# A change to a kernel

A Trainium2 kernel in raw Bass. Each change is traced through the code before it is run; then its result is given, and at the end why.

## The inputs

From the reference program:

~~~python
kernel_name = 'mk_perceiver_d2_seqx_r8_75a08e'
~~~

The reference program's inputs, by name, type and shape:

~~~text
x: float32 [8, 32, 256]
ctx_2048: float32 [8, 512, 256]
mask_BxS2_bk0: bool [8, 512]
L0_xattn_ln_w: float32 [256]
L0_xattn_ln_b: float32 [256]
L0_xattn_wq: float32 [2048, 256]
L0_xattn_wq_scale: float32 []
L0_xattn_q_in_scale: float32 [256]
L0_xattn_wqx: float32 [2048, 256]
L0_xattn_wqx_scale: float32 []
L0_xattn_qx_in_scale: float32 [256]
L0_xattn_wk: float32 [1024, 256]
L0_xattn_wk_scale: float32 []
L0_xattn_k_in_scale: float32 [256]
L0_xattn_wv: float32 [1024, 256]
L0_xattn_wv_scale: float32 []
L0_xattn_v_in_scale: float32 [256]
L0_xattn_w_kv_x: float32 [2048, 256]
L0_xattn_qln_w: float32 [128]
L0_xattn_qln_b: float32 [128]
L0_xattn_kln_w: float32 [128]
L0_xattn_kln_b: float32 [128]
L0_xattn_qxln_w: float32 [128]
L0_xattn_qxln_b: float32 [128]
L0_xattn_kxln_w: float32 [128]
L0_xattn_kxln_b: float32 [128]
L0_xattn_wproj: float32 [256, 4096]
L0_xattn_proj_w_scale: float32 []
L0_xattn_proj_in_scale: float32 []
L0_xattn_proj_smooth: float32 [4096]
L0_attn_Wxproj: float32 [129, 256]
L0_attn_Winproj: float32 [64, 256]
L0_attn_Woutproj: float32 [256, 64]
L0_attn_conv_w: float32 [256, 1, 4]
L0_attn_conv_b: float32 [256]
L0_attn_A_log: float32 [64]
L0_attn_D: float32 [256]
L0_ffn_Wr: float32 [256, 8]
L0_ffn_Wg: float32 [8, 256, 256]
L0_ffn_Wu: float32 [8, 256, 256]
L0_ffn_Wd: float32 [8, 256, 256]
L1_attn_Wq: float32 [256, 256]
L1_attn_Wk: float32 [256, 64]
L1_attn_Wv: float32 [256, 64]
L1_attn_Wo: float32 [256, 256]
L1_ffn_lut: float32 [16]
L1_ffn_gate_idx: int32 [688, 256]
L1_ffn_up_idx: int32 [688, 256]
L1_ffn_down_idx: int32 [256, 688]
~~~

## The kernel

This version passes the check below. Parts that the changes do not touch are left out, as marked.

~~~python
from contextlib import ExitStack
import concourse.bass as bass
from concourse import mybir
fp32 = mybir.dt.float32
fp32r = mybir.dt.float32r
bf16 = mybir.dt.bfloat16
u16 = mybir.dt.uint16
u8 = mybir.dt.uint8
i32 = mybir.dt.int32
ALU = mybir.AluOpType
ACT = mybir.ActivationFunctionType
AX = mybir.AxisListType.X
DS = bass.DynSlice
B, S, C, NK = 8, 32, 256, 512
T = B * S
TT, CT, KT = T // 128, C // 128, NK // 128
G, HPG, D = 8, 2, 128
NH = G * HPG
NCH = 6
VARIANT = [0, 0, 1, 3, 3, 2]
SCALED = [0, 1, 3, 2]
EPS = 1e-5
SSM = 64
NE = 8
INTER, IPAD = 688, 768
IT = IPAD // 128
LUTN = 16
# ... lines 28 to 72 left out
    at, done = {}, []
# ... lines 74 to 81 left out
        at[name] = spot
# ... lines 83 to 89 left out
RING_AT, RING_OWNER = {}, []
# ... lines 91 to 96 left out
def build(nc, io, out):
    ctx = ExitStack()
    with ctx:
        at, words = place()
        size = {name: w for name, w, *_ in WORDS}
        size["A"], at["A"] = size["A_first"] + size["A_last"], at["A_first"]
        def tensor(name, dtype):
            with ExitStack() as stack:
                if at[name]:
                    stack.enter_context(nc.sbuf_tensor(f"below_{name}_{dtype}", [128, at[name]], fp32))
                return stack.enter_context(nc.sbuf_tensor(f"{name}_{dtype}", [128, size[name]], dtype))
# ... lines 108 to 111 left out
        PS = ctx.enter_context(nc.psum_tensor("PS", [128, 4096], fp32))
        def sem(name):
            return ctx.enter_context(nc.semaphore(name))
        def buf(name, *dims, skip=0, dtype=fp32):
            n = 1
            for d in dims:
                n *= d
            wide = {fp32: 1, fp32r: 1, i32: 1, bf16: 2, u8: 4}[dtype]
            v = tensors[name, dtype if dtype == fp32r else fp32][:, skip:skip + -(-n // wide)]
            if dtype not in (fp32, fp32r):
                v = v.bitcast(dtype)
            if len(dims) == 2:
                return v.rearrange("p (a b) -> p a b", a=dims[0])
            if len(dims) == 3:
                return v.rearrange("p (a b c) -> p a b c", a=dims[0], b=dims[1])
            return v
        def bank(n, *dims):
            v = PS[:, n * 512:(n + 1) * 512]
            if len(dims) == 2:
                return v[:, 0:dims[0] * dims[1]].rearrange("p (a b) -> p a b", a=dims[0])
            if len(dims) == 3:
                return v[:, 0:dims[0] * dims[1] * dims[2]].rearrange("p (a b c) -> p a b c", a=dims[0], b=dims[1])
            return v
        consts, vec = buf("consts", NCONST), buf("vec", NVEC)
        def const(name):
            return consts[:, CONST[name]]
        def col(name, i=0):
            return vec[:, COL[name].start + i:COL[name].start + i + 1]
        ident, ones = const("ident"), const("ones")
# ... lines 141 to 148 left out
        st, mv = small(NH, 6), small(NH, 2)
        var, rs0, rs, nt = small(32), small(32), small(32), small(32)
        inv_scale, inv_smooth = small(4 * CT), small(2 * NH)
        amax, asum = small(32), small(32)
        ssq, krs0, krs = small(2, KT, G), small(KT, G), small(2, KT, G)
        kvar, knt, eps = small(KT, G), small(KT, G), small(1)
# ... lines 155 to 162 left out
        mixw, mixt = small(TT, NE), small(TT, NE)
        iota8, wide = small(TT, NE), small(128)
        attends = small(TT)
        assert _at[0] <= 936, _at
        x = buf("x", TT, C)
        h, hT = buf("h", TT, C), buf("hT", CT, T)
# ... lines 169 to 173 left out
        ln_var, ln_rstd, ln_done = sem("ln_var"), sem("ln_rstd"), sem("ln_done")
# ... lines 175 to 213 left out
        def newton(dve, step, r, r0, v, t):
            step(nc.vector.tensor_tensor(t, r0, r0, ALU.mult))
            step(nc.vector.scalar_tensor_tensor(t, t, -0.5, v, ALU.mult, ALU.mult))
            step(nc.vector.scalar_tensor_tensor(r, t, 1.5, r0, ALU.add, ALU.mult))
# ... lines 218 to 228 left out
        def act_rstd(act, step, n, k, src=None, scale=1.0):
            act.wait_ge(ln_var, k + 1)
            step(nc.scalar.activation(rs0[:, 0:n], mv[:, 0:n, 1] if src is None else src, ACT.Ln, scale=scale, bias=eps))
            nc.scalar.activation(rs0[:, 0:n], rs0[:, 0:n], ACT.Exp, scale=-0.5).then_inc(ln_rstd, 1)
# ... lines 233 to 255 left out
        RAW_SLOT = {0: 0, 1: 1, 2: 0, 3: 1, 4: 0}
# ... lines 257 to 279 left out
        lutw = buf("lutw", 3, CT * IPAD)
# ... lines 281 to 292 left out
        def keep_clock(n, nb):
            for _ in range(n):
                nc.tensor.matmul(bank(nb), busy[:, 0:128], busy, start=True, stop=True)
# ... lines 296 to 485 left out
            def step(b, k, prev=True, more=True, next_context=True):
                if more:
                    split_A(act, b + 1)
                if b:
                    for m in range(3):
                        leaf(act, b - 1, m)
                if prev:
                    inverse(b - 1)
                if next_context:
                    split_context(b + 2, k)
                if more:
                    for t in range(KT):
                        squares(b + 1, 1 - k, t)
                    key_rstd(b + 1, 1 - k)
                exponentials(b, k)
# ... lines 501 to 533 left out
        LUT_STEPS = 6
        def leaf(act, k, m):
            if k == 0:
                act.wait_ge(bits_ready, m + 1)
            elif k == 1:
                act.wait_ge(lut_term, m + 1)
            else:
                act.wait_ge(lut_added[m], 16 * (k - 1))
            nc.scalar.activation(lutt[:, m, :], low_bit[:, m, :], ACT.Identity, scale=lut_gap[:, k:k + 1],
                                 bias=col("lut", 2 * k)).then_inc(lut_leaf, 1)
        def term(dve, k, m):
            dve.wait_ge(lut_leaf, 3 * k + m + 1)
            nc.vector.scalar_tensor_tensor(lutt[:, m, :] if k else lutw[:, m, :], idx[:, m, :], float(2 * k),
                                           lutt[:, m, :], ALU.is_equal, ALU.mult).then_inc(lut_term, 1)
# ... lines 548 to 566 left out
        def loop_dve(dve, self_step, quantize_core):
# ... lines 568 to 676 left out
            def read_values(p, hf):
                dve.wait_ge(v_full, 2 * p + hf + 1)
                src = bank(3 if hf else 7, 8, 64)
# ... lines 680 to 682 left out
            def quantize_values(p, hf):
# ... lines 684 to 686 left out
                dst = catx[:, heads, DS(2 * S * p, 2 * S)]
# ... lines 688 to 744 left out
        keysT_all, keys_all = buf("keysT", CT, B, NK), buf("keys", B, KT, C)
        o_ = [0]
        def ssm(*dims):
# ... lines 748 to 756 left out
        wr = buf("ssmw", CT, NE, skip=4 * CT * SSM + C)
        assert o_[0] <= 2 * 2 * CT * T, o_
        wgu = [buf(name, 2, CT * C, skip=2 * k * CT * C) for name in ("gu_a", "gu_b") for k in range(2)]
        wdn = buf("down", NE, CT * C)
        wgu_lo = [buf(name, 2, CT * C, skip=2 * k * CT * C, dtype=fp32r) for name in ("gu_a", "gu_b") for k in range(2)]
        wgu_hi = [buf("gu_hi", 2, CT * C, skip=2 * k * CT * C, dtype=fp32r) for k in range(2)]
# ... lines 763 to 769 stand in the diff
        mask_u8 = buf("maskraw", TT, NK, dtype=u8)
        mask_raw = buf("maskraw", TT, NK // 4, dtype=i32)
        pr = buf("probs", TT, NK)
        pT = buf("probs", TT, KT * 128, skip=TT * NK)
        r_ = [0]
        def rot(*dims):
# ... lines 776 to 781 left out
        wq_r, wk_r, wv_r, wo_r = rot(CT, 512), rot(2 * CT, 128), rot(CT, 256), rot(2, C)
        qr = buf("rotact", 4, T)
        kr, kt2 = buf("rotact", T, skip=2048), buf("rotact", T, skip=2304)
        vr = buf("rotact", TT, 256, skip=2560)
        rs_ = buf("probs", 32, 32)
        rp_ = buf("rotact", 32, 32, skip=3072)
        oT = buf("probs", 2, T, skip=1024)
        sgf, hm = buf("ffn", IT, T), buf("ffn", IT, T, skip=IT * T)
        ld_w = {n: sem("ld_" + n) for n in ("ssm", "keysT", "keys", "mask", "rot")}
        ld_e, ld_down = [sem(f"ld_experts{n}") for n in range(4)], sem("ld_down")
        x_ready, turned, hT_ready, diag_d, hpad_zero = (sem(n) for n in (
# ... lines 793 to 795 left out
        route_full, gap_ready, gap_exp, gu_full, silu_ready, act_ready, down_full, moe_added = (sem(n) for n in (
            "route_full", "gap_ready", "gap_exp", "gu_full", "silu_ready", "act_ready", "down_full", "moe_added"))
        mask_ready, sc_full, sc_shift, sc_exp, pt_full, pt_ready, read_full = (sem(n) for n in (
            "mask_ready", "sc_full", "sc_shift", "sc_exp", "pt_full", "pt_ready", "read_full"))
        qkv_full, rot_ready, v_ready, rsc_full, rsc_shift, rsc_exp, rp_ready, rmix_full, oT_ready, wo_full = (
            sem(n) for n in ("qkv_full", "rot_ready", "v_ready", "rsc_full", "rsc_shift", "rsc_exp", "rp_ready",
                             "rmix_full", "oT_ready", "wo_full"))
# ... lines 803 to 809 stand in the diff
            sp.dma_start(w_ssmo, io["ssm_out"]).then_inc(ld_w["ssm"], 16)
            sp.dma_start(wr, io["router"]).then_inc(ld_w["ssm"], 16)
            sp.wait_ge(kx_full, 64)
            for e in range(4):
                sp.dma_start(wgu[e], io["gate_up"][e]).then_inc(ld_e[e], 16)
            sp.wait_ge(st_full, 32)
            sp.dma_start(wdn, io["down"]).then_inc(ld_down, 16)
            sp.wait_ge(loop_over, 3)
            for j in range(TT):
                for b4 in range(4):
                    sp.dma_start(mask_raw[32 * b4:32 * b4 + 32, j, :],
                                 io["mask"][4 * j + b4:4 * j + b4 + 1, :].broadcast_to([32, NK // 4])).then_inc(ld_w["mask"], 16)
            sp.wait_ge(proj_out, 2)
            for b in range(B):
                sp.dma_start(keysT_all[:, :, b, :], io["ctxT"][b]).then_inc(ld_w["keysT"], 16)
            for b in range(4):
                sp.dma_start(keys_all[:, b, :, :], io["ctx"][b]).then_inc(ld_w["keys"], 16)
            for e in range(4, NE):
# ... lines 828 to 834 stand in the diff
            sp.dma_start(wo_r, io["wo_rot"]).then_inc(ld_w["rot"], 16)
            for j in range(TT):
                sp.wait_ge(x_ready, XC["ffn"] + j)
                sp.dma_start(out[:, j, :], x[:, j, :]).then_inc(stored, 16)
            sp.wait_ge(stored, 16 * TT)
        def tail_pe(pe):
            def turn_norm(k, banks):
                for j in range(TT):
                    pe.wait_ge(ln_done, 2 * k + j)
                    for c in range(CT):
                        last = nc.tensor.transpose(bank(banks[j], CT, 128)[:, c, :], h[:, j, c * 128:c * 128 + 128], ident)
                    last.then_inc(turned, 1)
# ... lines 847 to 874 left out
            turn_norm(2, (6, 3))
            pe.wait_ge(hT_ready, 2)
            o = bank(7, TT, NE)
            for j in range(TT):
                for c in range(CT):
# ... lines 880 to 1022 stand in the diff
                last = nc.scalar.activation(diagD[:, c, :], ident, ACT.Copy, scale=col("ssm_d", c))
            last.then_inc(diag_d, 1)
            act_rstd(act, step, TT, 7)
            step(nc.scalar.activation(negA[0:SSM, :], col("a_log")[0:SSM, :], ACT.Exp))
            step(nc.scalar.activation(negA[0:SSM, :], negA[0:SSM, :], ACT.Copy, scale=-1.0))
# ... lines 1028 to 1030 left out
            nc.scalar.activation(sy, sy, ACT.Ln, bias=ones[0:SSM, 0:1]).then_inc(soft_out, 1)
            act.wait_ge(soft_in, 1)
            nc.scalar.activation(sa, sx, ACT.Exp, scale=negA[0:SSM, :]).then_inc(decay, 1)
            def hi_of_experts(e):
                act.wait_ge(ld_e[e % 4], 16 * (e // 4 + 1))
                if e > 1:
                    act.wait_ge(gu_full, 2 * e - 2)
                nc.scalar.activation(wgu_hi[e % 2], wgu[e % 4], ACT.Copy).then_inc(gu_hi_ready, 1)
            hi_of_experts(0)
            hi_of_experts(1)
            act_rstd(act, step, TT, 8)
            act.wait_ge(hT_ready, 2)
# ... lines 1043 to 1084 stand in the diff
            pool.wait_ge(gu_full, 3)
            step(nc.gpsimd.tensor_copy(mask, mask_u8))
            nc.gpsimd.tensor_scalar(negm, mask, -1.0, 1e30, ALU.add, ALU.mult).then_inc(mask_ready, 1)
            add_terms(pool, LUT_STEPS)
            add_terms(pool, LUT_STEPS + 1)
        def tail_dve(dve, step):
            def norm(k):
                dve.wait_ge(x_ready, k)
                stats(dve, step, TT, [x[:, j, :] for j in range(TT)], 6 + k)
                for j in range(TT):
                    nc.vector.tensor_scalar(h[:, j, :], x[:, j, :], mv[:, j, 0:1], rs[:, j:j + 1],
                                            ALU.subtract, ALU.mult).then_inc(ln_done, 1)
            def read_turned(k, banks):
                for j in range(TT):
                    dve.wait_ge(turned, 2 * k - 1 + j)
                    last = nc.vector.tensor_copy(hT[:, :, j * 128:j * 128 + 128], bank(banks[j], CT, 128))
                last.then_inc(hT_ready, 1)
# ... lines 1102 to 1137 left out
            step(nc.vector.memset(sa.rearrange("p (b s) -> p b s", b=B)[:, :, 0:1], 0.0))
            step(nc.vector.tensor_tensor_scan(sy, sa, su, 0.0, ALU.mult, ALU.add))
            nc.vector.tensor_tensor(sz, sy, bank(2)[0:SSM, T:2 * T], ALU.mult).then_inc(hm_ready, 1)
            def lo_of_experts(e):
# ... lines 1142 to 1154 stand in the diff
            step(nc.vector.tensor_copy(logit, bank(7, TT, NE)))
            def over(a):
                return a.unsqueeze(2).broadcast_to([128, TT, NE])
# ... lines 1158 to 1165 left out
            nc.vector.tensor_tensor(gate2[:, 1, :], top[:, 1, :], top[:, 0, :], ALU.subtract).then_inc(gap_ready, 1)
            dve.wait_ge(gap_exp, 1)
            step(nc.vector.tensor_scalar(gate2[:, 1, :], gate2[:, 0, :], 1.0, None, ALU.add))
            step(nc.vector.reciprocal(prob[:, 0, :], gate2[:, 1, :]))
            step(nc.vector.tensor_tensor(prob[:, 1, :], prob[:, 0, :], gate2[:, 0, :], ALU.mult))
# ... lines 1171 to 1276 stand in the diff
            sp.dma_start(x, io["x"]).then_inc(ld_x, 16)
            sp.dma_start(vec, io["vectors"]).then_inc(ld_const, 16)
            sp.dma_start(consts, io["consts"]).then_inc(ld_const, 16)
# ... lines 1280 to 1315 left out
        def _(pe):
# ... lines 1317 to 1366 left out
            def scores_core(n):
# ... lines 1368 to 1375 left out
                for g in range(4):
                    for j in range(TT):
                        for b4 in range(4):
                            q0, t0, c0 = 32 * b4, 128 * j + 32 * b4, (2 * g + j) * 64
# ... lines 1380 to 1382 left out
            def mix_core(n):
# ... lines 1384 to 1389 left out
                for g in range(4):
                    for j in range(TT):
                        for b4 in range(4):
                            q0, c0 = 32 * b4, (2 * g + j) * 64
# ... lines 1394 to 1417 left out
        def _(act):
# ... lines 1419 to 1426 left out
            def read_chunk(n, quarters=range(4)):
                for q in quarters:
# ... lines 1429 to 1436 left out
                    dst = v if n == 5 else raw[RAW_SLOT[n]]
# ... lines 1438 to 1663 left out
    cos, sin = np.cos(ang), np.sin(ang)
    sin = sin * np.where(d % 2 == 0, -1.0, 1.0)[:, None]
    mixed = np.where((np.arange(128) % 32 < 16)[:, None], cos, sin)
# ... lines 1667 to 1715 left out
~~~

## The check

Each version is built for the chip and then run in the instruction-level simulator with its race detector on. The run must end, and the outputs must be finite and agree with the reference within bounds. A version can fail by a data race, a semaphore race, a deadlock, NaN or inf, wrong values, a read of memory that it has not written, or a refusal by the build. The simulator fills memory that was never written with NaN and refuses most reads of bytes that still belong to an earlier tile.

## Change 1, to the kernel above

~~~diff
--- before.py
+++ after.py
@@ -763,7 +763,7 @@
         hT_hi, hT_lo = buf("hT_hi", CT, T, dtype=fp32r), buf("hT_lo", CT, T, dtype=fp32r)
         hT_hi_ready, hT_split, gu_hi_ready, gu_split = (sem(n) for n in (
             "hT_hi_ready", "hT_split", "gu_hi_ready", "gu_split"))
-        sg = [buf("moe", CT * T, skip=2 * k * CT * T) for k in range(2)]
+        sg = [buf("moe", CT, T, skip=2 * k * CT * T) for k in range(2)]
         am = [buf("moe", CT, T, skip=(2 * k + 1) * CT * T) for k in range(2)]
         mask = buf("mask", TT, NK)
         negm = buf("mask", TT, NK, skip=TT * NK)
@@ -803,7 +803,19 @@
         ffn_full, ffn_silu, ffn_ready, ffn_out, stored = (sem(n) for n in (
             "ffn_full", "ffn_silu", "ffn_ready", "ffn_out", "stored"))
         oT_ready_act, pt_ready_act = sem("oT_ready_act"), sem("pt_ready_act")
-        XC = {"proj": 1, "ssm": 2, "moe": 3, "read": 4, "rot": 5, "ffn": 6}
+        XC = {"proj": 1, "ssm": 2, "moe": 3, "read": 5, "rot": 7, "ffn": 9}
+        ITEMS = [(e, (0, 1)) for e in range(NE - 2)] + [(e, (j,)) for j in range(TT) for e in (NE - 2, NE - 1)]
+        def tokens(halves):
+            return slice(128 * halves[0], 128 * halves[-1] + 128)
+        def same_place(n):
+            return n - 2 if n < 8 else n - 4
+        def gate_bank(n):
+            return {8: 6, 9: 0}.get(n, 2 * (n % 2))
+        TURNED = {(3, 0): 2, (3, 1): 3, (4, 0): 4, (4, 1): 5, (5, 0): 3, (5, 1): 5}
+        SCORED, PROBED, READ, KEYED, ASKED, VALUED = (6, 7), (0, 1), (2, 3), (6, 1), (7, 2), (0, 3)
+        MATCHED, MIXED, PROJECTED = (4, 5), (6, 7, 0, 4), (1, 2)
+        HIDDEN, SUMMED = ((6, 7, 0, 4), (1, 2, 3, 5)), (6, 7)
+        FFN_PARTS = ((0, 4), (4, 6))
         def tail_sync(sp):
             sp.wait_ge(st_full, 28)
             sp.dma_start(w_ssm, io["ssm_in"]).then_inc(ld_w["ssm"], 16)
@@ -828,7 +840,7 @@
                 sp.wait_ge(gu_full, 2 * (e - 4) + 2)
                 sp.dma_start(wgu[e - 4], io["gate_up"][e]).then_inc(ld_e[e - 4], 16)
                 sp.dma_start(keys_all[:, e, :, :], io["ctx"][e]).then_inc(ld_w["keys"], 16)
-            sp.wait_ge(x_ready, XC["moe"])
+            sp.wait_ge(x_ready, XC["moe"] + 1)
             sp.dma_start(wq_r, io["wq_rot"]).then_inc(ld_w["rot"], 16)
             sp.dma_start(wk_r.rearrange("p (a c) n -> p a c n", a=2), io["wk_rot"]).then_inc(ld_w["rot"], 16)
             sp.dma_start(wv_r, io["wv_rot"]).then_inc(ld_w["rot"], 16)
@@ -880,143 +892,176 @@
                     last = nc.tensor.matmul(o[:, j, :], hT[:, c, j * 128:j * 128 + 128], wr[:, c, :],
                                             start=c == 0, stop=c == CT - 1)
             last.then_inc(route_full, 1)
-            def gate_up(e, k):
+            def gate_up(n):
+                e, halves = ITEMS[n]
+                k, t = n % 2, tokens(halves)
                 pe.wait_ge(gu_split, e + 1)
-                if e > 1:
-                    pe.wait_ge(act_ready, e - 1)
+                if n > 1:
+                    pe.wait_ge(act_ready, 7 if n == 9 else n - 1)
                 for i in range(2):
-                    o = bank(2 * k + i, CT, T)
+                    o = bank(gate_bank(n) + i, CT, T)
                     for m in range(CT):
                         for c in range(CT):
                             w = slice(c * C + m * 128, c * C + m * 128 + 128)
-                            nc.tensor.matmul(o[:, m, :], wgu_hi[k][:, i, w], hT_hi[:, c, :], start=c == 0, stop=False)
-                            nc.tensor.matmul(o[:, m, :], wgu_hi[k][:, i, w], hT_lo[:, c, :], start=False, stop=False)
-                            last = nc.tensor.matmul(o[:, m, :], wgu_lo[e % 4][:, i, w], hT_hi[:, c, :],
+                            nc.tensor.matmul(o[:, m, t], wgu_hi[k][:, i, w], hT_hi[:, c, t], start=c == 0, stop=False)
+                            nc.tensor.matmul(o[:, m, t], wgu_hi[k][:, i, w], hT_lo[:, c, t], start=False, stop=False)
+                            last = nc.tensor.matmul(o[:, m, t], wgu_lo[e % 4][:, i, w], hT_hi[:, c, t],
                                                     start=False, stop=c == CT - 1)
                     last.then_inc(gu_full, 1)
-            def down(e, k):
-                pe.wait_ge(act_ready, e + 1)
-                if e:
-                    pe.wait_ge(moe_added, e)
+            def down(n):
+                e, halves = ITEMS[n]
+                k = n % 2
+                pe.wait_ge(act_ready, n + 1)
+                if n:
+                    pe.wait_ge(moe_added, n)
                 o = bank(4 + k, TT, C)
-                for j in range(TT):
+                for j in halves:
                     for m in range(CT):
                         last = nc.tensor.matmul(o[:, j, :], am[k][:, m, j * 128:j * 128 + 128],
                                                 wdn[:, e, m * C:(m + 1) * C], start=m == 0, stop=m == CT - 1)
                 last.then_inc(down_full, 1)
             pe.wait_ge(hT_split, 1)
-            gate_up(0, 0)
-            gate_up(1, 1)
+            gate_up(0)
+            gate_up(1)
             pe.wait_ge(ld_down, 16)
-            down(0, 0)
-            for e in range(2, NE):
-                gate_up(e, e % 2)
-                down(e - 1, (e - 1) % 2)
-            down(7, 1)
-            keep_clock(20, 6)
-            turn_norm(3, (6, 3))
-            pe.wait_ge(hT_ready, 3)
-            pe.wait_ge(ld_w["keysT"], 16 * B)
-            for j in range(TT):
+            down(0)
+            for n in range(2, 7):
+                gate_up(n)
+                down(n - 1)
+            gate_up(7)
+            gate_up(8)
+            down(6)
+            gate_up(9)
+            down(7)
+            down(8)
+            down(9)
+            def turn_half(k, j):
+                pe.wait_ge(ln_done, 2 * k + j)
+                for c in range(CT):
+                    last = nc.tensor.transpose(bank(TURNED[k, j], CT, 128)[:, c, :], h[:, j, c * 128:c * 128 + 128], ident)
+                last.then_inc(turned, 1)
+            def read_scores(j):
+                pe.wait_ge(hT_ready, 3 + j)
                 for c in range(CT):
                     for b in range(4 * j, 4 * j + 4):
                         q0 = 32 * (b % 4)
-                        last = nc.tensor.matmul(bank(j)[q0:q0 + 32, :], hT[:, c, b * S:b * S + S], keysT_all[:, c, b, :],
+                        last = nc.tensor.matmul(bank(SCORED[j])[q0:q0 + 32, :], hT[:, c, b * S:b * S + S], keysT_all[:, c, b, :],
                                                 start=c == 0, stop=c == CT - 1, skip_group_check=True)
                 last.then_inc(sc_full, 1)
-            pe.wait_ge(ld_w["keys"], 16 * B)
-            for j in range(TT):
+            def turn_probs(j):
                 pe.wait_ge(sc_exp, j + 1)
                 for t in range(KT):
-                    last = nc.tensor.transpose(bank(2 + j, KT, 128)[:, t, :], pr[:, j, t * 128:t * 128 + 128], ident)
+                    last = nc.tensor.transpose(bank(PROBED[j], KT, 128)[:, t, :], pr[:, j, t * 128:t * 128 + 128], ident)
                 last.then_inc(pt_full, 1)
-            for j in range(TT):
-                pe.wait_ge(pt_ready_act if j else pt_ready, 1)
+            def read_mix(j):
+                pe.wait_ge(pt_ready_act, j + 1)
                 for t in range(KT):
                     for b in range(4 * j, 4 * j + 4):
                         q0 = 32 * (b % 4)
-                        last = nc.tensor.matmul(bank(4 + j)[q0:q0 + 32, 0:C], pT[:, j, t * 128 + q0:t * 128 + q0 + 32],
+                        last = nc.tensor.matmul(bank(READ[j])[q0:q0 + 32, 0:C], pT[:, j, t * 128 + q0:t * 128 + q0 + 32],
                                                 keys_all[:, b, t, :], start=t == 0, stop=t == KT - 1,
                                                 skip_group_check=True)
-            last.then_inc(read_full, 1)
-            keep_clock(16, 6)
-            turn_norm(4, (6, 7))
-            pe.wait_ge(hT_ready, 4)
-            pe.wait_ge(ld_w["rot"], 64)
-            for i in range(3):
-                o = bank(i, 2, T)
+                last.then_inc(read_full, 1)
+            turn_half(3, 0)
+            pe.wait_ge(ld_w["keysT"], 16 * B)
+            read_scores(0)
+            turn_half(3, 1)
+            read_scores(1)
+            turn_probs(0)
+            pe.wait_ge(ld_w["keys"], 16 * B)
+            pe.wait_ge(moe_added, 11)
+            read_mix(0)
+            turn_probs(1)
+            read_mix(1)
+            def rotary_inputs(j):
+                t = slice(128 * j, 128 * j + 128)
+                pe.wait_ge(hT_ready, 5 + j)
                 for a in range(2):
                     for c in range(CT):
-                        w = wk_r[:, a * CT + c, :] if i == 0 else wq_r[:, c, (2 * i + a - 2) * 128:(2 * i + a - 1) * 128]
-                        last = nc.tensor.matmul(o[:, a, :], w, hT[:, c, :], start=c == 0, stop=c == CT - 1)
+                        last = nc.tensor.matmul(bank(KEYED[j], 4, 128)[:, a, :], wk_r[:, a * CT + c, :], hT[:, c, t],
+                                                start=c == 0, stop=c == CT - 1)
                 last.then_inc(qkv_full, 1)
-            o = bank(5, TT, 256)
-            for j in range(TT):
+                for a in range(4):
+                    for c in range(CT):
+                        last = nc.tensor.matmul(bank(ASKED[j], 4, 128)[:, a, :], wq_r[:, c, a * 128:(a + 1) * 128],
+                                                hT[:, c, t], start=c == 0, stop=c == CT - 1)
+                last.then_inc(qkv_full, 1)
                 for c in range(CT):
-                    last = nc.tensor.matmul(o[:, j, :], hT[:, c, j * 128:j * 128 + 128], wv_r[:, c, :],
+                    last = nc.tensor.matmul(bank(VALUED[j])[:, 0:256], hT[:, c, t], wv_r[:, c, :],
                                             start=c == 0, stop=c == CT - 1)
-            last.then_inc(qkv_full, 1)
-            pe.wait_ge(rot_ready, 1)
-            for g in range(4):
-                for b in range(B):
-                    q0 = 32 * (b % 4)
-                    last = nc.tensor.matmul(bank(g)[q0:q0 + 32, (b // 4) * 128:(b // 4) * 128 + 128],
-                                            kr[32 * g:32 * g + 32, b * S:b * S + S],
-                                            qr[32 * g:32 * g + 32, :, b * S:b * S + S], start=True, stop=True)
-                if g % 2:
-                    last.then_inc(rsc_full, 1)
-            pe.wait_ge(v_ready, 1)
-            keep_clock(28, 6)
-            rpv = rs_.rearrange("p (g j h a) q -> p g j a h q", g=4, j=TT, h=2)
-            for half in range(2):
-                pe.wait_ge(rp_ready, half + 1)
+                last.then_inc(qkv_full, 1)
+            def rotary_scores(j):
+                pe.wait_ge(rot_ready, j + 1)
+                for g in range(4):
+                    for b in range(4 * j, 4 * j + 4):
+                        q0 = 32 * (b % 4)
+                        last = nc.tensor.matmul(bank(MATCHED[j])[q0:q0 + 32, g * 128:g * 128 + 128],
+                                                kr[32 * g:32 * g + 32, b * S:b * S + S],
+                                                qr[32 * g:32 * g + 32, :, b * S:b * S + S], start=True, stop=True)
+                last.then_inc(rsc_full, 1)
+            def rotary_mix(j):
+                rpv = rs_.rearrange("p (j g h a) q -> p g j a h q", g=4, j=TT, h=2)
+                pe.wait_ge(v_ready, j + 1)
+                pe.wait_ge(rp_ready, j + 1)
+                if j:
+                    pe.wait_ge(oT_ready_act, 1)
                 for b4 in range(4):
                     q0 = 32 * b4
-                    for j in range(TT):
-                        for g in (2 * half, 2 * half + 1):
-                            for a in range(2):
-                                last = nc.tensor.matmul(bank(4 + b4)[32 * g:32 * g + 32, j * 64:j * 64 + 64],
-                                                        vr[q0:q0 + 32, j, 128 * a + 32 * g:128 * a + 32 * g + 32],
-                                                        rpv[q0:q0 + 32, g, j, a], start=a == 0, stop=a == 1)
-            last.then_inc(rmix_full, 1)
-            pe.wait_ge(oT_ready, 1)
-            pe.wait_ge(oT_ready_act, 1)
-            o = bank(0, TT, C)
-            for j in range(TT):
+                    for g in range(4):
+                        for a in range(2):
+                            last = nc.tensor.matmul(bank(MIXED[b4])[32 * g:32 * g + 32, 0:64],
+                                                    vr[q0:q0 + 32, j, 128 * a + 32 * g:128 * a + 32 * g + 32],
+                                                    rpv[q0:q0 + 32, g, j, a], start=a == 0, stop=a == 1)
+                last.then_inc(rmix_full, 1)
+            def rotary_out(j):
+                pe.wait_ge(oT_ready_act, j + 1)
                 for h2 in range(2):
-                    last = nc.tensor.matmul(o[:, j, :], oT[:, h2, j * 128:j * 128 + 128], wo_r[:, h2, :],
+                    last = nc.tensor.matmul(bank(PROJECTED[j])[:, 0:C], oT[:, h2, j * 128:j * 128 + 128], wo_r[:, h2, :],
                                             start=h2 == 0, stop=h2 == 1)
-            last.then_inc(wo_full, 1)
-            keep_clock(14, 6)
-            turn_norm(5, (6, 7))
-            pe.wait_ge(hT_ready, 5)
+                last.then_inc(wo_full, 1)
+            turn_half(4, 0)
+            pe.wait_ge(sc_shift, 2)
+            pe.wait_ge(ld_w["rot"], 64)
+            rotary_inputs(0)
+            turn_half(4, 1)
+            rotary_scores(0)
+            rotary_inputs(1)
+            rotary_scores(1)
+            keep_clock(7, 1)
+            rotary_mix(0)
+            rotary_out(0)
+            keep_clock(7, 2)
+            rotary_mix(1)
+            def ffn_in(j):
+                t = slice(128 * j, 128 * j + 128)
+                pe.wait_ge(hT_ready, 7 + j)
+                for p, (i0, i1) in enumerate(FFN_PARTS):
+                    for m in range(2):
+                        o = bank(HIDDEN[j][2 * p + m], 4, 128)
+                        for i in range(i0, i1):
+                            for c in range(CT):
+                                w0 = c * IPAD + i * 128
+                                last = nc.tensor.matmul(o[:, i - i0, :], lutw[:, m, w0:w0 + 128], hT[:, c, t],
+                                                        start=c == 0, stop=c == CT - 1)
+                        last.then_inc(ffn_full, 1)
+            def ffn_down(j):
+                for i in range(IT):
+                    if i in (0, 4):
+                        pe.wait_ge(ffn_ready, 2 * j + i // 4 + 1)
+                    last = nc.tensor.matmul(bank(SUMMED[j])[:, 0:C], hm[:, i, j * 128:j * 128 + 128],
+                                            lutw[:, 2, i * C:(i + 1) * C], start=i == 0, stop=i == IT - 1)
+                last.then_inc(ffn_out, 1)
+            turn_half(5, 0)
+            rotary_out(1)
+            pe.wait_ge(rsc_shift, 2)
             for m in range(2):
                 pe.wait_ge(lut_added[m], 16 * (LUTN // 2 - 1))
-            for i in range(IT // 2):
-                for m in range(2):
-                    o = bank(2 * i + m, 2, T)
-                    for a in range(2):
-                        for c in range(CT):
-                            w0 = c * IPAD + (2 * i + a) * 128
-                            last = nc.tensor.matmul(o[:, a, :], lutw[:, m, w0:w0 + 128], hT[:, c, :],
-                                                    start=c == 0, stop=c == CT - 1)
-                    last.then_inc(ffn_full, 1)
+            ffn_in(0)
+            turn_half(5, 1)
+            ffn_in(1)
             pe.wait_ge(lut_added[2], 16 * (LUTN // 2 - 1))
-            for j in range(TT):
-                o = bank(6 + j, TT, C)
-                for i in range(IT):
-                    if j == 0 and i % 2 == 0:
-                        pe.wait_ge(ffn_ready, i // 2 + 1)
-                    last = nc.tensor.matmul(o[:, j, :], hm[:, i, j * 128:j * 128 + 128],
-                                            lutw[:, 2, i * C:(i + 1) * C], start=i == 0, stop=i == IT - 1)
-                last.then_inc(ffn_out, 1)
-        def turn_heads(copy, quadrants, done):
-            for b4 in quadrants:
-                src = bank(4 + b4, TT, 2, S)
-                dst = oT.rearrange("p a (j q) -> p j a q", j=TT)[:, :, :, 32 * b4:32 * b4 + 32]
-                for j in range(TT):
-                    last = copy(dst[:, j], src[:, j])
-            last.then_inc(done, 1)
+            ffn_down(0)
+            ffn_down(1)
         def tail_act(act, step):
             act.wait_ge(loop_over, 3)
             for c in range(CT):
@@ -1043,42 +1088,66 @@
             nc.scalar.activation(hT_hi, hT, ACT.Copy).then_inc(hT_hi_ready, 1)
             act.wait_ge(gap_ready, 1)
             nc.scalar.activation(gate2[:, 0, :], gate2[:, 1, :], ACT.Exp).then_inc(gap_exp, 1)
-            def silu(e, k):
-                act.wait_ge(gu_full, 2 * e + 1)
-                if e > 1:
-                    act.wait_ge(act_ready, e - 1)
-                nc.scalar.activation(sg[k], bank(2 * k), ACT.Silu).then_inc(silu_ready, 1)
+            def silu(n):
+                k, t = n % 2, tokens(ITEMS[n][1])
+                act.wait_ge(gu_full, 2 * n + 1)
+                if n > 1:
+                    act.wait_ge(act_ready, same_place(n) + 1)
+                nc.scalar.activation(sg[k][:, :, t], bank(gate_bank(n), CT, T)[:, :, t], ACT.Silu).then_inc(silu_ready, 1)
             nc.scalar.preload_act_table(ACT.Silu)
-            silu(0, 0)
-            hi_of_experts(2)
-            for e in range(1, NE):
-                silu(e, e % 2)
-                if e + 2 < NE:
-                    hi_of_experts(e + 2)
-                if 4 <= e <= 6:
-                    leaf(act, LUTN // 2 - 1, e - 4)
+            for n in range(len(ITEMS)):
+                silu(n)
+                if n + 2 < NE:
+                    hi_of_experts(n + 2)
+                if 4 <= n <= 6:
+                    leaf(act, LUTN // 2 - 1, n - 4)
             nc.scalar.preload_act_table_set("natural_log_exp_and_others")
-            act_rstd(act, step, TT, 9)
-            for j in range(TT):
+            def half_rstd(k, j):
+                act.wait_ge(ln_var, 2 * k + 4 + j)
+                step(nc.scalar.activation(rs0[:, j:j + 1], mv[:, j, 1:2], ACT.Ln, bias=eps))
+                nc.scalar.activation(rs0[:, j:j + 1], rs0[:, j:j + 1], ACT.Exp, scale=-0.5).then_inc(ln_rstd, 1)
+            def read_exponentials(j):
                 act.wait_ge(sc_shift, j + 1)
                 nc.scalar.activation(pr[:, j, :], pr[:, j, :], ACT.Exp, bias=amax[:, j:j + 1],
                                      accum_out=asum[:, j:j + 1]).then_inc(sc_exp, 1)
-            act.wait_ge(pt_full, 2)
-            nc.scalar.activation(pT[:, 1, :], bank(3), ACT.Copy).then_inc(pt_ready_act, 1)
-            act_rstd(act, step, TT, 10)
-            act.wait_ge(qkv_full, 4)
-            nc.scalar.activation(vr, bank(5, TT, 256), ACT.Copy).then_inc(v_ready, 1)
-            for half in range(2):
-                act.wait_ge(rsc_shift, half + 1)
-                r = rs_[:, 16 * half:16 * half + 16, :]
+            def copy_probs(j):
+                act.wait_ge(pt_full, j + 1)
+                nc.scalar.activation(pT[:, j, :], bank(PROBED[j]), ACT.Copy).then_inc(pt_ready_act, 1)
+            def copy_values(j):
+                act.wait_ge(qkv_full, 3 * j + 3)
+                nc.scalar.activation(vr[:, j, :], bank(VALUED[j])[:, 0:256], ACT.Copy).then_inc(v_ready, 1)
+            def rotary_exponentials(j):
+                act.wait_ge(rsc_shift, j + 1)
+                r = rs_[:, 16 * j:16 * j + 16, :]
                 nc.scalar.activation(r, r, ACT.Exp, scale=0.25).then_inc(rsc_exp, 1)
-            act.wait_ge(rmix_full, 1)
-            turn_heads(nc.scalar.copy, (2, 3), oT_ready_act)
-            act_rstd(act, step, TT, 11)
+            def turn_heads(j):
+                act.wait_ge(rmix_full, j + 1)
+                for b4 in range(4):
+                    last = nc.scalar.copy(oT[:, :, 128 * j + 32 * b4:128 * j + 32 * b4 + 32], bank(MIXED[b4], 8, 2, S)[:, 0])
+                last.then_inc(oT_ready_act, 1)
+            half_rstd(3, 0)
+            half_rstd(3, 1)
+            read_exponentials(0)
+            copy_probs(0)
+            read_exponentials(1)
+            copy_probs(1)
+            half_rstd(4, 0)
+            half_rstd(4, 1)
+            copy_values(0)
+            rotary_exponentials(0)
+            copy_values(1)
+            rotary_exponentials(1)
+            turn_heads(0)
+            half_rstd(5, 0)
+            turn_heads(1)
+            half_rstd(5, 1)
             nc.scalar.preload_act_table(ACT.Silu)
-            for i in range(IT // 2):
-                act.wait_ge(ffn_full, 2 * i + 1)
-                nc.scalar.activation(sgf[:, 2 * i:2 * i + 2, :], bank(2 * i, 2, T), ACT.Silu).then_inc(ffn_silu, 1)
+            for j in range(TT):
+                t = slice(128 * j, 128 * j + 128)
+                for p, (i0, i1) in enumerate(FFN_PARTS):
+                    act.wait_ge(ffn_full, 4 * j + 2 * p + 1)
+                    nc.scalar.activation(sgf[:, i0:i1, t], bank(HIDDEN[j][2 * p], 4, 128)[:, 0:i1 - i0, :], ACT.Silu)\
+                        .then_inc(ffn_silu, 1)
         def tail_pool(pool, step):
             pool.wait_ge(ld_w["mask"], 16 * B)
             pool.wait_ge(proj_out, 2)
@@ -1142,13 +1211,13 @@
                 dve.wait_ge(gu_hi_ready, e + 1)
                 nc.vector.tensor_tensor(wgu_lo[e % 4], wgu[e % 4], wgu_hi[e % 2], ALU.subtract).then_inc(gu_split, 1)
             lo_of_experts(0)
-            lo_of_experts(1)
             dve.wait_ge(ssm_out_full, 1)
             nc.vector.tensor_tensor(x, x, bank(5, TT, C), ALU.add).then_inc(x_ready, 1)
             norm(2)
             read_turned(2, (6, 3))
             dve.wait_ge(hT_hi_ready, 1)
             nc.vector.tensor_tensor(hT_lo, hT, hT_hi, ALU.subtract).then_inc(hT_split, 1)
+            lo_of_experts(1)
             dve.wait_ge(route_full, 1)
             iota = const("iota")[:, 0:NE].unsqueeze(1).broadcast_to([128, TT, NE])
             step(nc.vector.tensor_scalar(iota8, iota, float(NE), None, ALU.add))
@@ -1171,106 +1240,169 @@
             step(nc.vector.tensor_tensor(mixw, oh[0], over(prob[:, 0, :]), ALU.mult))
             step(nc.vector.tensor_tensor(mixt, oh[1], over(prob[:, 1, :]), ALU.mult))
             nc.vector.tensor_tensor(mixw, mixw, mixt, ALU.add).then_inc(moe_added, 1)
-            def activate(e, k):
-                dve.wait_ge(silu_ready, e + 1)
-                step(nc.vector.tensor_scalar(sg[k], sg[k], 7.0, -7.0, ALU.min, ALU.max))
-                dve.wait_ge(gu_full, 2 * e + 2)
-                if e > 1:
-                    dve.wait_ge(down_full, e - 1)
-                nc.vector.tensor_tensor(am[k], sg[k].rearrange("p (m t) -> p m t", m=CT), bank(2 * k + 1, CT, T),
-                                        ALU.mult).then_inc(act_ready, 1)
-            def add_expert(e, k):
-                dve.wait_ge(down_full, e + 1)
-                dve.wait_ge(moe_added, e + 1)
+            def activate(n):
+                k, t = n % 2, tokens(ITEMS[n][1])
+                dve.wait_ge(silu_ready, n + 1)
+                step(nc.vector.tensor_scalar(sg[k][:, :, t], sg[k][:, :, t], 7.0, -7.0, ALU.min, ALU.max))
+                dve.wait_ge(gu_full, 2 * n + 2)
+                if n > 1:
+                    dve.wait_ge(down_full, same_place(n) + 1)
+                nc.vector.tensor_tensor(am[k][:, :, t], sg[k][:, :, t], bank(gate_bank(n) + 1, CT, T)[:, :, t], ALU.mult)\
+                    .then_inc(act_ready, 1)
+            def add_expert(n):
+                e, halves = ITEMS[n]
+                k = n % 2
+                dve.wait_ge(down_full, n + 1)
+                dve.wait_ge(moe_added, n + 1)
                 o = bank(4 + k, TT, C)
-                for j in range(TT):
-                    last = nc.vector.scalar_tensor_tensor(x[:, j, :], o[:, j, :],
-                                                          mixw[:, j, e:e + 1],
-                                                          x[:, j, :], ALU.mult, ALU.add)
+                for j in halves:
+                    last = nc.vector.scalar_tensor_tensor(x[:, j, :], o[:, j, :], mixw[:, j, e:e + 1], x[:, j, :],
+                                                          ALU.mult, ALU.add)
                 last.then_inc(moe_added, 1)
-            activate(0, 0)
+            def half_stats(k, j):
+                dve.wait_ge(x_ready, 2 * k - 3 + j)
+                step(nc.vector.bn_stats(st[:, j, :], x[:, j, :]))
+                nc.vector.bn_aggr(mv[:, j, :], st[:, j, :]).then_inc(ln_var, 1)
+                dve.wait_ge(ln_var, 2 * k + 4 + j)
+                step(nc.vector.tensor_scalar(var[:, j:j + 1], mv[:, j, 1:2], EPS, None, ALU.add))
+            def half_normal(k, j):
+                dve.wait_ge(ln_rstd, 2 * k + 4 + j)
+                newton(dve, step, rs[:, j:j + 1], rs0[:, j:j + 1], var[:, j:j + 1], nt[:, j:j + 1])
+                nc.vector.tensor_scalar(h[:, j, :], x[:, j, :], mv[:, j, 0:1], rs[:, j:j + 1], ALU.subtract, ALU.mult)\
+                    .then_inc(ln_done, 1)
+            def read_half(k, j):
+                dve.wait_ge(turned, 2 * k - 1 + j)
+                nc.vector.tensor_copy(hT[:, :, 128 * j:128 * j + 128], bank(TURNED[k, j], CT, 128)).then_inc(hT_ready, 1)
+            def lut_end(m):
+                term(dve, LUT_STEPS + 1, m)
+            activate(0)
             lo_of_experts(2)
-            activate(1, 1)
+            activate(1)
             lo_of_experts(3)
-            add_expert(0, 0)
-            for e in range(2, NE):
-                activate(e, e % 2)
-                if e + 2 < NE:
-                    lo_of_experts(e + 2)
-                add_expert(e - 1, (e - 1) % 2)
-                if e < 5:
-                    term(dve, LUT_STEPS, e - 2)
-                if e == 4:
+            add_expert(0)
+            for n in range(2, 7):
+                activate(n)
+                if n + 2 < NE:
+                    lo_of_experts(n + 2)
+                add_expert(n - 1)
+                if n < 5:
+                    term(dve, LUT_STEPS, n - 2)
+                else:
+                    lut_end(n - 5)
+                if n == 4:
                     dve.wait_ge(mask_ready, 1)
                     step(nc.vector.tensor_reduce(attends, mask, AX, ALU.max))
-            add_expert(7, 1)
+            activate(7)
+            activate(8)
+            add_expert(6)
+            activate(9)
+            add_expert(7)
             dve.wait_ge(moe_added, 9)
             nc.vector.memset(nt[:, 29:30], 0.0).then_inc(x_ready, 1)
-            norm(3)
-            read_turned(3, (6, 3))
-            for j in range(TT):
+            half_stats(3, 0)
+            add_expert(8)
+            half_normal(3, 0)
+            add_expert(9)
+            dve.wait_ge(moe_added, 11)
+            nc.vector.memset(nt[:, 29:30], 0.0).then_inc(x_ready, 1)
+            read_half(3, 0)
+            half_stats(3, 1)
+            half_normal(3, 1)
+            def masked_scores(j):
                 dve.wait_ge(sc_full, j + 1)
-                step(nc.vector.scalar_tensor_tensor(pr[:, j, :], bank(j), C ** -0.5, negm[:, j, :], ALU.mult, ALU.add))
+                step(nc.vector.scalar_tensor_tensor(pr[:, j, :], bank(SCORED[j]), C ** -0.5, negm[:, j, :], ALU.mult, ALU.add))
+            def read_maxima(j):
                 nc.vector.tensor_reduce(amax[:, j:j + 1], pr[:, j, :], AX, ALU.max, negate=True).then_inc(sc_shift, 1)
-            dve.wait_ge(pt_full, 1)
-            nc.vector.tensor_copy(pT[:, 0, :], bank(2)).then_inc(pt_ready, 1)
-            dve.wait_ge(sc_exp, 2)
-            step(nc.vector.reciprocal(asum[:, 0:TT], asum[:, 0:TT]))
-            step(nc.vector.tensor_tensor(asum[:, 0:TT], asum[:, 0:TT], attends, ALU.mult))
-            for m in range(2):
-                term(dve, LUT_STEPS + 1, m)
-            dve.wait_ge(read_full, 1)
-            for j in range(TT):
-                last = nc.vector.scalar_tensor_tensor(x[:, j, :], bank(4 + j)[:, 0:C], asum[:, j:j + 1], x[:, j, :],
-                                                      ALU.mult, ALU.add)
-            last.then_inc(x_ready, 1)
-            norm(4)
-            read_turned(4, (6, 7))
-            def turned_by(name, n):
-                return const(name).unsqueeze(1).broadcast_to([128, n * B, S])
-            for i in range(3):
-                dve.wait_ge(qkv_full, i + 1)
-                if i == 0:
-                    k1, k2 = (v.rearrange("p (b s) -> p b s", b=B) for v in (kr, kt2))
-                    o = bank(0, 2 * B, S)
-                    nc.vector.tensor_tensor(k1, o[:, 0:B, :], turned_by("cos", 1), ALU.mult)
-                    step(nc.vector.tensor_tensor(k2, o[:, B:2 * B, :], turned_by("sin", 1), ALU.mult))
-                    nc.vector.tensor_tensor(kr, kr, kt2, ALU.add)
-                else:
-                    q = qr[:, 2 * i - 2:2 * i, :].rearrange("p a (b s) -> p (a b) s", b=B)
-                    last = nc.vector.tensor_tensor(q, bank(i, 2 * B, S), turned_by("mixed", 2), ALU.mult)
-            last.then_inc(rot_ready, 1)
-            for half in range(2):
-                dve.wait_ge(rsc_full, half + 1)
-                m = slice(16 * half, 16 * half + 16)
-                src = PS[:, 1024 * half:1024 * half + 1024].rearrange("p (g q) -> p g q", g=2)[:, :, 0:256]
-                step(nc.vector.transpose(rs_[:, m, :].rearrange("p (g a) q -> p g (a q)", g=2), src))
+            def read_weights(j):
+                dve.wait_ge(sc_exp, j + 1)
+                step(nc.vector.reciprocal(asum[:, j:j + 1], asum[:, j:j + 1]))
+                step(nc.vector.tensor_tensor(asum[:, j:j + 1], asum[:, j:j + 1], attends[:, j:j + 1], ALU.mult))
+            def add_read(j):
+                dve.wait_ge(read_full, j + 1)
+                nc.vector.scalar_tensor_tensor(x[:, j, :], bank(READ[j])[:, 0:C], asum[:, j:j + 1], x[:, j, :],
+                                               ALU.mult, ALU.add).then_inc(x_ready, 1)
+            masked_scores(0)
+            read_half(3, 1)
+            read_maxima(0)
+            masked_scores(1)
+            read_maxima(1)
+            read_weights(0)
+            lut_end(2)
+            add_read(0)
+            half_stats(4, 0)
+            read_weights(1)
+            half_normal(4, 0)
+            read_half(4, 0)
+            add_read(1)
+            half_stats(4, 1)
+            half_normal(4, 1)
+            def rotate_keys(j):
+                t = slice(128 * j, 128 * j + 128)
+                dve.wait_ge(qkv_full, 3 * j + 1)
+                k1, k2 = (v[:, t].rearrange("p (b s) -> p b s", b=4) for v in (kr, kt2))
+                o1, o2 = (bank(KEYED[j], 4, 4, S)[:, a] for a in range(2))
+                cos, sin = (const(name).unsqueeze(1).broadcast_to([128, 4, S]) for name in ("cos", "sin"))
+                nc.vector.tensor_tensor(k1, o1, cos, ALU.mult)
+                step(nc.vector.tensor_tensor(k2, o2, sin, ALU.mult))
+                nc.vector.tensor_tensor(kr[:, t], kr[:, t], kt2[:, t], ALU.add)
+            def rotate_queries(j):
+                t = slice(128 * j, 128 * j + 128)
+                mixed = const("mixed").unsqueeze(1).broadcast_to([128, 4, S])
+                dve.wait_ge(qkv_full, 3 * j + 2)
+                for a in range(4):
+                    last = nc.vector.tensor_tensor(qr[:, a, t].rearrange("p (b s) -> p b s", b=4),
+                                                   bank(ASKED[j], 4, 4, S)[:, a], mixed, ALU.mult)
+                last.then_inc(rot_ready, 1)
+            def rotary_shift(j):
+                m = slice(16 * j, 16 * j + 16)
+                dve.wait_ge(rsc_full, j + 1)
+                step(nc.vector.transpose(rs_[:, m, :].rearrange("p a q -> p (a q)"), bank(MATCHED[j])))
                 step(nc.vector.tensor_reduce(amax[:, m], rs_[:, m, :], AX, ALU.max))
                 nc.vector.tensor_tensor(rs_[:, m, :], rs_[:, m, :], amax[:, m].unsqueeze(2).broadcast_to([128, 16, 32]),
                                         ALU.subtract).then_inc(rsc_shift, 1)
-            for half in range(2):
-                m = slice(16 * half, 16 * half + 16)
-                dve.wait_ge(rsc_exp, half + 1)
+            def rotary_sums(j):
+                m = slice(16 * j, 16 * j + 16)
+                dve.wait_ge(rsc_exp, j + 1)
                 step(nc.vector.tensor_reduce(asum[:, m], rs_[:, m, :], AX, ALU.add))
                 step(nc.vector.reciprocal(asum[:, m], asum[:, m]))
+            def rotary_weights(j):
+                m = slice(16 * j, 16 * j + 16)
                 step(nc.vector.tensor_tensor(rp_[:, m, :], rs_[:, m, :], asum[:, m].unsqueeze(2)
                                              .broadcast_to([128, 16, 32]), ALU.mult))
                 nc.vector.transpose(rs_[:, m, :], rp_[:, m, :]).then_inc(rp_ready, 1)
-            dve.wait_ge(rmix_full, 1)
-            turn_heads(nc.vector.tensor_copy, (0, 1), oT_ready)
-            term(dve, LUT_STEPS + 1, 2)
-            dve.wait_ge(wo_full, 1)
-            nc.vector.tensor_tensor(x, x, bank(0, TT, C), ALU.add).then_inc(x_ready, 1)
-            norm(5)
-            read_turned(5, (6, 7))
-            for i in range(IT // 2):
-                dve.wait_ge(ffn_silu, i + 1)
-                dve.wait_ge(ffn_full, 2 * i + 2)
-                nc.vector.tensor_tensor(hm[:, 2 * i:2 * i + 2, :], sgf[:, 2 * i:2 * i + 2, :], bank(2 * i + 1, 2, T),
-                                        ALU.mult).then_inc(ffn_ready, 1)
+            def add_rotary(j):
+                dve.wait_ge(wo_full, j + 1)
+                nc.vector.tensor_tensor(x[:, j, :], x[:, j, :], bank(PROJECTED[j])[:, 0:C], ALU.add).then_inc(x_ready, 1)
+            rotate_keys(0)
+            read_half(4, 1)
+            rotate_queries(0)
+            rotary_shift(0)
+            rotate_keys(1)
+            rotate_queries(1)
+            rotary_sums(0)
+            rotary_weights(0)
+            rotary_shift(1)
+            add_rotary(0)
+            half_stats(5, 0)
+            rotary_sums(1)
+            half_normal(5, 0)
+            rotary_weights(1)
+            read_half(5, 0)
+            add_rotary(1)
+            half_stats(5, 1)
+            half_normal(5, 1)
+            read_half(5, 1)
+            for j in range(TT):
+                t = slice(128 * j, 128 * j + 128)
+                for p, (i0, i1) in enumerate(FFN_PARTS):
+                    dve.wait_ge(ffn_silu, 2 * j + p + 1)
+                    dve.wait_ge(ffn_full, 4 * j + 2 * p + 2)
+                    nc.vector.tensor_tensor(hm[:, i0:i1, t], sgf[:, i0:i1, t],
+                                            bank(HIDDEN[j][2 * p + 1], 4, 128)[:, 0:i1 - i0, :], ALU.mult)\
+                        .then_inc(ffn_ready, 1)
             for j in range(TT):
                 dve.wait_ge(ffn_out, j + 1)
-                nc.vector.tensor_tensor(x[:, j, :], x[:, j, :], bank(6 + j, TT, C)[:, j, :], ALU.add).then_inc(x_ready, 1)
+                nc.vector.tensor_tensor(x[:, j, :], x[:, j, :], bank(SUMMED[j])[:, 0:C], ALU.add).then_inc(x_ready, 1)
         block = ctx.enter_context(nc.Block())
         @block.sync
         def _(sp):
~~~

### Trace

1. Hunks in order.
- `sg` becomes [CT, T].
- `XC` is renumbered. ITEMS, tokens, same_place and gate_bank appear, with bank tables TURNED to SUMMED.
- The sync wait for the rotary weights becomes `XC["moe"] + 1`, which is 4.
- PE: gate_up and down run per item. The read, rotary and ffn stages run per half j (turned, sc_full, pt_full, read_full, qkv_full, rsc_full, rmix_full, wo_full, ffn_full).
- ACT: silu per item, half_rstd, copies of probs and values, turn_heads only on ACT, sgf per half.
- DVE: `lo_of_experts(1)` moves later. activate and add_expert run per item, norms per half, the lut terms move earlier, and rotary and ffn run per half.

2. Items: n=0..5 are experts 0..5 with both halves; 6=(6,0), 7=(7,0), 8=(6,1), 9=(7,1). Gate banks are 0/1 or 2/3 by parity, then 6/7 for n=8 and 0/1 for n=9. gate_up(2) waits act_ready 1, so silu(0) and activate(0) have read banks 0/1. gate_up(7) waits 6 (item 5 used 2/3). gate_up(8) takes 6/7, whose printed earlier users (turned k=2, routing) were read before activate(0). gate_up(9) waits 7, and item 6 was the last on 0/1.

3. Is `sg` or `am` overwritten while in use? silu(8) waits act_ready `same_place(8)+1` = 5: item 4 was the last in sg[0] half 1, since item 6 holds half 0. activate(8) waits down_full 5, activate(9) waits 6. Columns 0:128 and 128:256 of each m are disjoint. wgu_hi[0] still holds expert 6 for item 8, because `if n + 2 < NE` stops the splits at expert 7.

4. Can the tail of the experts deadlock? PE runs gu7, gu8, down6, gu9, down7, down8, down9. DVE runs act7, act8, add6, act9, add7. act8 needs gu_full 18, which PE gives before down6. down6 needs act_ready 7 and moe_added 6 (add4). act9 needs gu9, which follows down6 only. down7 needs moe_added 7 (add5), down8 needs 8 (add6), down9 needs 9 (add7). All are issued earlier on DVE, so the chain advances.

5. x[:, 0] is final at moe_added 9 (mixw gives 1, add0..add7 give 9). The memset then raises x_ready to 3. x[:, 1] is final at 11, with x_ready 4. `half_stats` waits 2k-3+j: 3,4 / 5,6 / 7,8. Reads give 5,6, rotary 7,8, ffn 9,10, and the store waits 9 and 10. These agree.

6. Norm counters. stats(8) implies ln_var 9, so the halves give 10..15, matching `2*k+4+j`. turned was 4 after k=2; the halves give 5..10, matching `2*k-1+j`. hT_ready was 2, and 3..8 match 3+j, 5+j and 7+j. For ln_done, the kept wait is 2k+j, 4 and 5 at k=2. The first contribution lies in lines left out, but the kept form moves by two per norm, as before.

7. Moved lut work. DVE n=5 waits lut_leaf 22; ACT issues leaf(7,0) at n=4 after lut_added[0] of 96. term(6,0..2) comes at DVE n=2..4, and Pool passes `gu_full, 3` before its adds. DVE n=6 needs leaf(7,1), issued at ACT n=5. lut_end(2) needs leaf(7,2) at ACT n=6. No cycle shows. Pool's add code is left out. `lo_of_experts(1)` still precedes the gu_split 2 that gate_up(1) needs, and nothing before it waits on gate_up.

8. Read banks. turned(3,0) is bank 2 and turned(3,1) bank 3: item 7's data was consumed at act_ready 8, below the 10 that down(9) waits. Scores 6/7: item 8 consumed at 9. Probs 0/1: item 9 consumed at 10. READ 2/3: hT_ready 3 and 4 have been waited. On ACT, copy_probs(0) needs pt_full 1, then read_exponentials(1); PE read_mix(0) needs pt_ready_act 1. turn_probs(1) needs sc_exp 2. No circular wait. The first score exponential needs sc_shift 1, after both half_rstd calls, which masked_scores does not hold back.

9. Rotary banks. turned(4,0) in 4 and (4,1) in 5 follow moe_added 11. Keys/queries 6 and 7 follow `sc_shift, 2`; values bank 0 and keys bank 1 follow pt_ready_act; banks 2 and 3 in the second half follow hT_ready 6, after both add_read calls. MATCHED 4 and 5 follow hT_ready 5 and 6. MIXED 6,7,0,4 follow rot_ready 1, v_ready 1 and rp_ready 1. The second mix waits oT_ready_act 1. keep_clock bank 1 and bank 2 are free once rotary_scores(1) has waited rot_ready 2.

10. Does one bank for all g break the array rule? `kr[32 * g:32 * g + 32...]` puts g=0..3 on four row tiles writing `bank(MATCHED[j])[q0:q0+32]`; previously each g had bank(g). The Trainium skill's PSUM page says different row tiles writing one bank × quadrant at once collide on silicon. Columns g*128 are disjoint, each matmul is its own start/stop group, and TensorE writes land in issue order, so the values stay right. The kept scores_core picks columns by `(2 * g + j) * 64`, but its matmul lines are left out. Whether the simulator models this collision is not settled by printed lines; it stays open as a risk.

11. Layout: score columns are g*128+a4*32+q. The 32×32 transposes give rs_ index 16j+4g+a4, matching `"p (j g h a) q"`. The mix writes (h,q) into 64 columns, and `bank(MIXED[b4], 8, 2, S)[:, 0]` reads exactly those as [2,32]. oT reuses words 1024..1535, pT half 0, after read_mix. rs_ reuses pr after turn_probs. rp_, vr, kr and kt2 do not overlap.

12. Rotary order. DVE: shift0, keys1, queries1, sums0 (rsc_exp 1), weights0, shift1 (rsc_full 2), add_rotary(0). ACT: values0, exp0, values1 (qkv_full 6), exp1 (rsc_shift 2), heads0 (rmix_full 1). PE: mix0 needs rp_ready 1, out0 needs heads0. Then half_rstd(5,0) frees half_normal(5,0), weights1 frees mix1, and turn_half(5,0), heads1, out1, add_rotary(1) follow. It advances.

13. Ffn. Turned(5,0) in bank 3: v_ready 2 waited. Hidden 6,7,0,4 follow oT_ready_act 2. Turned(5,1) in bank 5 follows `rsc_shift, 2`. Hidden 1,2,3,5 follow hT_ready 8, after add_rotary(1) and both read_half calls. SUMMED 6/7 follow ffn_ready 1, which covers the ACT read of 6 and the DVE read of 7. ffn_full counts 4j+2p+m+1 match.

14. Same-engine reuse: x, mv and rs per half are rewritten only after a turned wait that follows the ln_done reader. The second memset of nt[29] comes after `x_ready` 3. asum and amax are rewritten after waits or steps.

15. No certain fault appears. The riskiest access is the four row tiles in MATCHED; next come the buffer placements left out. For the interleaved `am` halves, the `same_place(n) + 1` wait closes the danger. The forecast is a pass, with a bank conflict as the main alternative.

Verdict before the run: it passes the check (chance of passing: 80 in 100).

### Result

The version failed with a data race.

~~~text
PsumBankConflict: PSUM bank conflict (core 0): PE WRITE(PS) and the earlier PE WRITE(PS) both use PSUM bank 4, partitions 0-31, and nothing orders them: the earlier instruction is PE instruction #1597 and engine PE is only synchronized with PE instructions through #1596. PSUM collision: two Tensor Engine matmuls from different row tiles (stationary operands at SBUF partitions 0 and 32, tiling mode 32x32) write the same PSUM bank quadrant (partitions 0-31 and 0-31) without ordering. The PE array runs different row tiles of one tiling mode concurrently; on trn2 this is NRT error 1004 (PSUM_COLLISION) at 4 or more fp32 columns per matmul and silently wrong sums at 1-2 columns.
Prior Instruction I-2025 :  PE Matmult wait:S[rot_ready]>=1 out=[dt.float32@PS_set+2048:[[4096, 32], [1, 128]]] in=[dt.float32@rotact_dt.float32_set:[[4096, 32], [256, 4], [1, 32]], dt.float32@rotact_dt.float32_set+2048:[[4096, 32], [1, 32]]] start_tensor_calc=True stop_tensor_calc=True tile_size=(32, 32) tile_position=(0, 0) 
Current Instruction I-2029 :  PE Matmult out=[dt.float32@PS_set+2176:[[4096, 32], [1, 128]]] in=[dt.float32@rotact_dt.float32_set+131072:[[4096, 32], [256, 4], [1, 32]], dt.float32@rotact_dt.float32_set+133120:[[4096, 32], [1, 32]]] start_tensor_calc=True stop_tensor_calc=True tile_size=(32, 32) tile_position=(32, 0) 
~~~

## Trying a fix

Step 10 left this open: I-2025 and I-2029 are g=0 and g=1 at b=0, row tiles 0 and 32 in bank 4, partitions 0-31. Waiting on `rsc_full` after each g orders the tiles and keeps one bank per half; `rotary_mix` already gives each row tile its own bank.

~~~diff
--- before.py
+++ after.py
@@ -994,4 +994,6 @@
                 pe.wait_ge(rot_ready, j + 1)
                 for g in range(4):
+                    if g:
+                        pe.wait_ge(rsc_full, 4 * j + g)
                     for b in range(4 * j, 4 * j + 4):
                         q0 = 32 * (b % 4)
@@ -999,5 +1001,5 @@
                                                 kr[32 * g:32 * g + 32, b * S:b * S + S],
                                                 qr[32 * g:32 * g + 32, :, b * S:b * S + S], start=True, stop=True)
-                last.then_inc(rsc_full, 1)
+                    last.then_inc(rsc_full, 1)
             def rotary_mix(j):
                 rpv = rs_.rearrange("p (j g h a) q -> p g j a h q", g=4, j=TT, h=2)
@@ -1356,5 +1358,5 @@
             def rotary_shift(j):
                 m = slice(16 * j, 16 * j + 16)
-                dve.wait_ge(rsc_full, j + 1)
+                dve.wait_ge(rsc_full, 4 * j + 4)
                 step(nc.vector.transpose(rs_[:, m, :].rearrange("p a q -> p (a q)"), bank(MATCHED[j])))
                 step(nc.vector.tensor_reduce(amax[:, m], rs_[:, m, :], AX, ALU.max))
~~~

Each group of four matmuls starts only after the last matmul of the previous g has completed, so no two row tiles meet in bank 4 or 5. The counts run 1 to 4 and 5 to 8, and `rotary_shift` waits 4 and 8. The fifth increment follows `rot_ready` 2, itself later than the first DVE wait, so no semaphore race arises. The rest of the rotary and ffn stages has not run yet and may hide a second fault. Chance of passing: 85 in 100.

The patched version passed the check.

The run confirms that waiting between the row tiles cures the conflict and that the counts 4 and 8 hold; it was not run on a chip. One bank per half stays; `rsc_full` now rises four times per half instead of once. Given up is the overlap of the four row tiles: a wait on the last `b` holds all four quadrants. Giving each `g` its own bank, with `rotary_shift` reading across them, would be another place to mend; it needs four free banks per half.

## Why change 1 failed

The rule is per bank and quadrant, so disjoint columns do not help. It comes from the message, and the Trainium skill's PSUM page agrees: different row tiles may not write one bank at the same time, and software must order them. Before the change `bank(g)` gave each row tile its own bank. A chip would be harmed: the page gives an error at 4 or more fp32 columns per matmul, and these have 128.

The trace in hindsight. Step 10 found the exact lines and the exact rule, then set them aside: "TensorE writes land in issue order, so the values stay right". Issue order does not protect writes from different row tiles, and the page it cited says such writes raise an error. Correct values would not have saved the version either, since the check runs a race detector and its data races include bank conflicts.

The step then left open "Whether the simulator models this collision", and step 15 kept it as the riskiest access but wrote "No certain fault appears". The printed lines sufficed to find the unordered writes: `kr[32 * g:...]` fixes the row tile, `MATCHED[j]` fixes one bank for all g, and the g loop held no wait, which is what the patched version adds. The removed matmul, whose output began with `bank(g)[q0:q0 + 32, `, showed the separation being taken away.

Step 9 tested MATCHED against earlier uses of banks 4 and 5, never against its own writes. The lookalike `scores_core` could settle nothing, as its matmul lines are left out.

To carry over. When a change packs matmuls of one tiling mode whose operands start at different SBUF partitions (0, 32, 64, 96) into fewer PSUM banks, check that no two row tiles write the same bank and quadrant without a wait or an explicit drain; disjoint columns and queue order do not protect them.
